# A change to a kernel

A Trainium2 kernel in raw Bass. Each change is traced through the code before it is run; then its result is given, and at the end why.

## The inputs

From the reference program:

~~~python
kernel_name = 'mk_seq_preln_d1_jaxref_r8_b95a69'
~~~

The reference program's inputs, by name, type and shape:

~~~text
L0_attn_x: float32 [4, 512, 128]
L0_attn_ln_g: float32 [128]
L0_attn_ln_b: float32 [128]
L0_attn_W_in: float32 [128, 512]
L0_attn_conv_w: float32 [256, 4]
L0_attn_conv_b: float32 [256]
L0_attn_W_xp: float32 [256, 40]
L0_attn_W_dt: float32 [8, 256]
L0_attn_b_dt: float32 [256]
L0_attn_A_log: float32 [256, 16]
L0_attn_D_param: float32 [256]
L0_attn_W_out: float32 [256, 128]
L0_attn_res_scale: float32 [1]
L0_ffn_t_emb: float32 [4, 128]
L0_ffn_sw1: float32 [128, 256]
L0_ffn_sb1: float32 [256]
L0_ffn_sw3: float32 [128, 256]
L0_ffn_sb3: float32 [256]
L0_ffn_sw2: float32 [256, 128]
L0_ffn_sb2: float32 [128]
L0_ffn_w1: float32 [8, 128, 128]
L0_ffn_b1: float32 [8, 128]
L0_ffn_w2: float32 [8, 128, 128]
L0_ffn_b2: float32 [8, 128]
~~~

## The kernel

This version passes the check below. Parts that the changes do not touch are left out, as marked.

~~~python
import concourse.bass as bass
from concourse import mybir
from contextlib import ExitStack
SEQS, T, D = 4, 512, 128
E, N, R, TAPS = 256, 16, 8, 4
HALF = 2
CH = T // 128
EXPERTS, CLASS = 8, T // 8
HID = 256
VECS = 2 + 5 * HALF + EXPERTS
VECS1 = 2 + 2 * HALF
EPS = 1e-5
KEEP = T + TAPS - 1
PAIRS = N // 2
UNITS = SEQS * N
LATE, JOBS = SEQS - 1, SEQS + 1
ROWS_KEPT, DRIVES, HCS, BANKS = 5, 3, 3, 2
LEAD = 2
MERGED = N * LATE
FLOOR, RESET = 1e-28, 1e32
ON_POOL, LATE_POOL = (1, 5, 10, 13), (1, 5, 9, 13)
VIA_RING = (2, 3)
ROW_DT, ROWS = 2 * N, 2 * N + R
FIRST = {
# ... lines 25 to 33 left out
EARLY = {
# ... lines 35 to 37 left out
    "DVE": {0: [("tr1", 1)], 42: [("bt", 0)]},
    "ACT": {1: [("sp1", 0)], 3: [("u", 1)], 4: [("cols2", 0)], 5: [("tr1", 2), ("diag", 0)], 9: [("tr1", 3)], 11: [("xres", 0)],
            12: [("bias", 0)], 13: [("e2h", 0)], 14: [("z", 1)], 16: [("xres", 1)], 33: [("xres", 2)], 40: [("fo", 0)], 48: [("xres", 3)]},
    "POOL": {2: [("wdt1", 0)], 43: [("x1b", 1)]}, "SP": {42: [("store", 0)]},
}
MOVED = [(s, 0) for s in ("fo0", "fo1", "fo2", "bt", "fo", "store")] + [("x1b", 1), ("y0", 0)]
PROJ = {
    "PE": {0: ["u0a"], 1: ["u0b"], 2: ["u1a", "u1b"], 5: ["xd"], 6: ["z0", "z1"], 8: ["dt0", "dt1"]},
    "ACT": {2: ["u"], 5: ["xd"], 6: ["z"], 8: ["sp"]},
    "DVE": {},
    "POOL": {10: ["wdt0"], 12: ["wdt1"]},
    "SP": {6: ["bc_out"]},
}
FFN = {
    "PE": {4: ["wo"], 8: ["tr2"], 10: ["s0", "s1"], 11: ["g0", "g1"], 13: ["eu0", "eu1"], 16: ["fo0", "fo1", "fo2"], 21: ["bt"]},
    "ACT": {7: ["xn2"], 8: ["tr2"], 10: ["s"], 12: ["g"], 14: ["eu"], 17: ["fo"]},
    "DVE": {-8: ["y0"], 0: ["y1"], 5: ["wo", "ln2"], 22: ["bt"]},
    "POOL": {6: ["fac2"], 8: ["x1b"], 14: ["hs"]},
    "SP": {22: ["store"]},
}
TAIL = {
    "PE": {1: [("wo", 2)], 2: [("hot", 8), ("bt", 1)], 4: [("tr2", 2)], 5: [("s0", 2), ("s1", 2)], 6: [("g0", 2), ("g1", 2)],
           8: [("eu0", 2), ("eu1", 2)], 9: [("hot", 8), ("wo", 3)], 10: [("fo0", 2)], 11: [("fo1", 2), ("fo2", 2)], 12: [("tr2", 3)],
           13: [("bt", 2), ("sh", 3)], 14: [("eh", 3), ("gh", 3)]},
    "ACT": {3: [("xn2", 2)], 4: [("tr2", 2)], 5: [("s", 2)], 7: [("g", 2)], 8: [("eu", 2)], 11: [("xn2", 3)],
            12: [("fo", 2), ("tr2", 3)], 13: [("silu", 3), ("sh", 3), ("gelu", 3)], 14: [("eh", 3), ("silu", 4)]},
    "DVE": {0: [("y1", 2)], 2: [("wo", 2), ("ln2", 2)], 3: [("bt", 1)], 4: [("y0", 3)], 8: [("y1", 3)], 10: [("wo", 3), ("ln2", 3)],
            12: [("y2", 3)], 13: [("bt", 2)], 15: [("gh", 3)]},
    "POOL": {2: [("fac2", 2)], 7: [("x1b", 2)], 8: [("hs", 2)], 10: [("fac2", 3)], 14: [("x1b", 3)]},
    "SP": {4: [("store", 1)], 14: [("store", 2)]},
}
LAST = {
    "PE": [("acc", 3), ("wo", 4), ("fo0", 3), ("fo1", 3), ("fo2", 3), ("hot", 5), ("tr2", 4), ("hot", 4), ("sh", 4), ("gh", 4), ("eh", 4), ("bt", 3),
           ("fo0", 4), ("fo1", 4), ("fo2", 4), ("bt", 4)],
    "ACT": [("fo", 3), ("tr2", 4), ("sh", 4), ("gelu", 4), ("eh", 4), ("fo", 4), ("store", 4)],
    "DVE": [("y3", 3), ("wo", 4), ("ln2", 4), ("xn2", 4), ("gh", 4), ("bt", 3), ("bt", 4)],
    "POOL": [("fac2", 4), ("x1b", 4)],
    "SP": [("store", 3), ("store", 4)],
}
SPARE = ("gh", "eh", "fo")
TAKES = {"u0a": ["u0"], "u1a": ["u1"], "fo0": ["fo"],
         **{s: [s] for s in ("trA", "trB", "cA", "cB0", "xdA", "xdB", "dtA", "dtB", "cols", "cols2", "bias", "tr1", "z0", "z1", "xd", "dt0", "dt1", "row0", "row1", "row2", "row3", "wo", "tr2", "s0", "s1", "g0",
                             "g1", "eu0", "eu1", "sh", "gh", "eh", "bt")}}
FILLS = {"cB1": ["cB1"], "u0b": ["u0"], "u1b": ["u1"], "fo2": ["fo"], **{s: v for s, v in TAKES.items() if s not in ("u0a", "u1a", "fo0")}}
def on_pool(g):
    return g % N in (ON_POOL if g < N * LATE else LATE_POOL)
def multiplied(g):
    return sum(on_pool(i) == on_pool(g) for i in range(g + 1))
def parts(g):
    b, n = divmod(g, N)
    if b < LATE:
        hf, p = divmod(n, PAIRS)
        return b, hf, 2 * p, 2, 0
    part, q = divmod(n, 4)
    return b, part % 2, 4 * q, 4, T // 2 * (part // 2)
def length(b):
    return PAIRS if b < LATE else PAIRS // 2
def added(q):
    return PAIRS * min(q + 1, 2 * LATE) + PAIRS // 2 * max(q + 1 - 2 * LATE, 0)
def seq_of(j):
    return min(j, LATE)
def chunks(j):
    return range(CH) if j < LATE else range(CH // 2 * (j - LATE), CH // 2 * (j - LATE + 1))
def chunks_to(j):
    return sum(len(chunks(i)) for i in range(j + 1))
def early_half(s):
    at = T // 2 if "B" in s else 0
    return slice(at, at + T // 2)
def merged(g):
    return g >= MERGED
def stretches(b):
    return 0 if not merged(N * b) else 2 if b == LATE else 1
def tokens_of(j):
    return slice(128 * chunks(j).start, 128 * chunks(j).stop)
def added_after(g):
    if on_pool(g):
        return []
    if g == UNITS - 2:
        return [g - 1, g]
    return [g, g - 1] if g % length(g // N) and on_pool(g - 1) else [g]
ENDS = [added(q) for q in range(2 * LATE + 4)]
TURN = {g: i for i, g in enumerate(a for g in range(UNITS) for a in added_after(g))}
# ... lines 120 to 135 left out
def numbers(steps, spare=()):
    names = [(name, item[1]) for item in order("PE")
             if item[0] in steps and (item[0] != "tr1" or item[1] in VIA_RING) for name in steps[item[0]]]
    names = [(name, b) for name, b in names if b < JOBS - 1 or name not in spare]
    return {name: u for u, name in enumerate(names)}
def experts_of(j):
    return [(11 * j + 7919 * k) % EXPERTS for k in range(2)]
def classes_of(e):
    first, second = [j for j in range(8) if e in experts_of(j)]
    return slice(first, second + 1, second - first)
def build(nc, x, ln_g, ln_b, W_in, conv_w, conv_b, W_xp, W_dt, b_dt, A_log, D_param, W_out, res_scale,
          sw1, sb1, sw3, sb3, sw2, sb2, w1, b1, w2, b2, route, out):
    f32 = mybir.dt.float32
    ALU, ACT = mybir.AluOpType, mybir.ActivationFunctionType
    USES, FILLED = numbers(TAKES, SPARE), numbers(FILLS)
    bc_scratch = nc.dram_tensor("bc_scratch", (SEQS, 2, N, T), f32, kind="Internal").ap()
    with ExitStack() as ctx:
        def sb(name, shape, dt=f32):
            return ctx.enter_context(nc.sbuf_tensor(name, shape, dt))
        def ps(name, shape):
            return ctx.enter_context(nc.psum_tensor(name, shape, f32))
        def sem(name):
            return ctx.enter_context(nc.semaphore(name))
        ident, zeros = sb("ident", [128, 128]), sb("zeros", [128, 128])
# ... lines 160 to 170 left out
        w_out = sb("w_out", [128, HALF, D])
        d_diag = sb("d_diag", [128, HALF, 128])
        rs_col = sb("rs_col", [128, 1])
# ... lines 174 to 180 left out
        xin = sb("xin", [128, SEQS, CH, D])
        stat1, stat2 = sb("stat1", [128, SEQS, CH, 6]), sb("stat2", [128, SEQS, CH, 6])
        mv1, mv2 = sb("mv1", [128, SEQS, CH, 2]), sb("mv2", [128, SEQS, CH, 2])
        both, inv1, scale_r, shift_r, inv2 = (
            sb(n, [128, SEQS, CH]) for n in ("both", "inv1", "scale_r", "shift_r", "inv2"))
# ... lines 186 to 196 left out
        w_e2, yg = sb("w_e2", [128, EXPERTS, 128]), sb("yg", [128, HALF, T])
        x1, x1b = sb("x1", [128, CH, D]), sb("x1b", [128, CH, D])
        xn2, xT = sb("xn2", [128, CH, D]), sb("xT", [128, T])
# ... lines 200 to 203 left out
        xn = [hs1[:, b].rearrange("p (c d) -> p c d", c=CH) for b in range(2)]
        xn += [he[:, CH * b:CH * b + CH] for b in range(2)]
        fo = hs1[:, 0]
        res = sb("res", [128, 2, CH, D])
        yacc = ps("yacc", [128, T])
        decay = ps("decay", [128, ROWS_KEPT, T])
        bank = [ps(f"bank{i}", [128, T]) for i in range(BANKS)]
        tap_banks = decay[:, 3:5, :]
        taps = tap_banks.rearrange("p b t -> p (b t)").rearrange("p (e k) -> p e k", k=TAPS)
        spare = {"cB1": decay[:, 0], "gh": decay[:, 1], "eh": decay[:, 0], "fo": decay[:, 2]}
        x_in = [sem(f"x_in{b}") for b in range(SEQS)]
        in_vecs, in_vecs2, in_w_in, in_w_mid, in_w_scan, in_w_ffn = (
            sem(n) for n in ("in_vecs", "in_vecs2", "in_w_in", "in_w_mid", "in_w_scan", "in_w_ffn"))
        const_ok, pad_ok, zero_ok, conv_ok, xpw_ok = (sem(n) for n in ("const_ok", "pad_ok", "zero_ok", "conv_ok", "xpw_ok"))
        a_ok, aneg_ok, e2h_ok, bias_ok, cols_ok = (sem(n) for n in ("a_ok", "aneg_ok", "e2h_ok", "bias_ok", "cols_ok"))
        end_ok, end_pool_ok, decay_at_ok, cols2_ok, diag_ok, early_ok, route_ok = sem("end_ok"), sem("end_pool_ok"), sem("decay_at_ok"), sem("cols2_ok"), sem("diag_ok"), sem("early_ok"), sem("route_ok")
        stat1_ok, mv1_ok, fac1_ok, facr_ok, stat2_ok, mv2_ok, fac2_ok, var1_ok = (
            sem(n) for n in ("stat1_ok", "mv1_ok", "fac1_ok", "facr_ok", "stat2_ok", "mv2_ok", "fac2_ok", "var1_ok"))
        pool_chain, in_taps, taps_ok, dt_half_ok, u2_half_ok = sem("pool_chain"), sem("in_taps"), sem("taps_ok"), sem("dt_half_ok"), sem("u2_half_ok")
        xn_ok, xres_ok, xnT_ok, u2_ok = (sem(n) for n in ("xn_ok", "xres_ok", "xnT_ok", "u2_ok"))
        small_ok, bc_out = sem("small_ok"), sem("bc_out")
        b_in, c_in = ([sem(f"{n}_in{i}") for i in range(PAIRS)] for n in ("b", "c"))
        dt_ok, wdt_ok = sem("dt_ok"), sem("wdt_ok")
        gz_ok = [sem(f"gz_ok{i}") for i in range(2)]
        filled = sem("filled")
        freed = [sem(f"freed{i}") for i in range(BANKS)]
        decay_ok, drive0_ok, drive_ok, scan_ok, hc_ok, hcp_ok, yacc_ok = (
            sem(n) for n in ("decay_ok", "drive0_ok", "drive_ok", "scan_ok", "hc_ok", "hcp_ok", "yacc_ok"))
        yg_ok, x1_ok, x1b_ok, xn2_ok, xT_ok = (sem(n) for n in ("yg_ok", "x1_ok", "x1b_ok", "xn2_ok", "xT_ok"))
        hs1_ok, gs_ok, hs_ok, he_ok, fo_ok, res_ok = (sem(n) for n in ("hs1_ok", "gs_ok", "hs_ok", "he_ok", "fo_ok", "res_ok"))
        stored = [sem(f"stored{i}") for i in range(2)]
        def tokens(v):
            return v.rearrange("(c p) d -> p c d", c=CH)
        def of_class(v):
            return v.rearrange("p (j i) -> p j i", j=8)
        def half_he(j, e):
            at = 64 * (EXPERTS * (j - LATE) + e)
            return he[:, :, :].rearrange("p e i -> p (e i)")[:, at:at + 64]
        def weigh(eng, on, b, hf):
            eng.wait_ge(dt_ok, 2 * b + hf + 1)
            eng.wait_ge(u2_ok, 2 * (b + 1))
            if b >= 2:
                eng.wait_ge(scan_ok, 2 * (N * (b - 2) + PAIRS * (hf + 1)))
            out, in0, in1, cuts = wdt[:, b % 2, hf], dt[:, b % 2, hf], u2[:, b % 2, hf], stretches(b)
            if cuts:
                out, in0, in1 = (v.rearrange("p (s t) -> p s t", s=cuts) for v in (out, in0, in1))
                on.tensor_tensor(out=out[:, :, 0], in0=dt_at[:, hf, 0:cuts], in1=in1[:, :, 0], op=ALU.mult)
                out, in0, in1 = out[:, :, 1:], in0[:, :, 1:], in1[:, :, 1:]
            on.tensor_tensor(out=out, in0=in0, in1=in1, op=ALU.mult).then_inc(wdt_ok, 1)
        def store(eng, j, jj):
            at, cs, b = slice(64 * jj, 64 * jj + 64), slice(chunks(j).start, chunks(j).stop), seq_of(j)
            eng.dma_start(tokens(out[b])[at, cs], res[at, b % 2, cs]).then_inc(stored[b % 2], 16)
        def drives(g):
            return g
        def kept(r):
            return decay[:, r % ROWS_KEPT, :]
        def product(g):
            return hcp if on_pool(g) else hc[:, (multiplied(g) - 1) % HCS]
        def by_state(v, states):
            return v.rearrange("p k t -> p (k t)").rearrange("p (n t) -> p n t", n=states)
        def rows(g, k):
            b, hf, n0, states, t0 = parts(g)
            return bcbc[:, n0:n0 + states, k, t0:t0 + 2 * T // states]
        block = ctx.enter_context(nc.Block())
        @block.sync
        def _(sp):
            for b in range(SEQS):
                for jj in range(2):
                    sp.dma_start(xin[64 * jj:64 * jj + 64, b], tokens(x[b])[64 * jj:64 * jj + 64]).then_inc(x_in[b], 16)
                if b == 0:
                    sp.dma_start(w_in[:, :], W_in).then_inc(in_w_in, 16)
# ... lines 275 to 279 left out
            sp.dma_start(route_sb[:, :, :], route).then_inc(in_w_ffn, 16)
            sp.dma_start(w_out[:, :, :], W_out.rearrange("(h p) d -> p h d", p=128)).then_inc(in_w_ffn, 16)
            sp.dma_start(w_s1[:, :], sw1).then_inc(in_w_ffn, 16)
            sp.dma_start(w_s3[:, :], sw3).then_inc(in_w_ffn, 16)
            sp.dma_start(w_s2[:, :, :], sw2.rearrange("(h p) d -> p h d", p=128)).then_inc(in_w_ffn, 16)
            sp.dma_start(w_e1[:, :, :], w1.rearrange("e c h -> c e h")).then_inc(in_w_ffn, 16)
            sp.dma_start(w_e2[:, :, :], w2.rearrange("e h c -> h e c")).then_inc(in_w_ffn, 16)
            sp.dma_start(rs_col[:, :], res_scale.partition_broadcast(128)).then_inc(in_w_ffn, 16)
            def rows_in(b, p, k):
                sp.dma_start(bcbc[:, 2 * p:2 * p + 2, k, :],
                             bc_scratch[b, k, 2 * p:2 * p + 2].partition_broadcast(128)).then_inc((b_in, c_in)[k][p], 16)
            def load_bc(b, p):
                if b >= 1:
                    g = N * (b - 1) + PAIRS + p
                    sp.wait_ge(drive_ok, drives(g))
                    sp.wait_ge(hcp_ok if on_pool(g) else hc_ok, multiplied(g))
                for k in range(2):
                    rows_in(b, p, k)
# ... lines 298 to 324 left out
            def link(ins):
                chain[0] += 1
                ins.then_inc(pool_chain, 1)
                pool.wait_ge(pool_chain, chain[0])
# ... lines 329 to 427 left out
        def _(act):
# ... lines 429 to 435 left out
            def full(step, b):
                act.wait_ge(filled, FILLED[step, b] + 1)
                if (step, b) not in USES:
                    return spare[step], None
                u = USES[step, b]
                return bank[u % BANKS], u % BANKS
            def free(k):
                if k is not None:
                    act.sem_inc(freed[k], 1)
            def exp_set():
                nc.scalar.preload_act_table_set("exp_and_others")
# ... lines 447 to 466 left out
            def silu_u(hf, b):
                m, k = full(f"u{hf}", b)
                if b >= 2:
                    act.wait_ge(yg_ok, 2 * (b - 1))
                fn(u2[:, b % 2, hf], m[:, :], ACT.Silu, bias=cb_col[:, hf:hf + 1]).then_inc(u2_ok, 1)
                act.wait_ge(u2_ok, 2 * b + hf + 1)
                act.sem_inc(freed[k], 1)
            def silu_z(hf, b):
                m, k = full(f"z{hf}", b)
                if b >= 2:
                    act.wait_ge(yg_ok, 2 * (b - 1))
                fn(gz[:, b % 2, hf], m[:, :], ACT.Silu).then_inc(gz_ok[b % 2], 1)
                act.wait_ge(gz_ok[b % 2], 2 * (b // 2) + hf + 1)
                act.sem_inc(freed[k], 1)
# ... lines 481 to 493 left out
            def silu_set():
                nc.scalar.preload_act_table_set("silu_and_others")
            def softplus_set():
                nc.scalar.preload_act_table_set("softplus")
            for item in order("ACT"):
# ... lines 499 to 519 left out
                elif s == "cols":
                    m, k = full(s, b)
                    fn(cols[:, 0:VECS1], m[:, 0:VECS1], ACT.Identity).then_inc(cols_ok, 1)
                    act.wait_ge(cols_ok, 1)
                    act.sem_inc(freed[k], 1)
                elif s == "cols2":
                    act.wait_ge(in_w_ffn, 16 * 10)
                    fn(route_i[:, :, :], route_sb[:, :, :].rearrange("e c (jj i) -> e i (c jj)", jj=2)[:, 0:CLASS // 4, :],
                       ACT.Identity).then_inc(route_ok, 1)
                    m, k = full(s, b)
                    fn(cols[:, VECS1:VECS], m[:, 0:VECS - VECS1], ACT.Identity).then_inc(cols2_ok, 1)
                    act.wait_ge(cols2_ok, 1)
                    act.sem_inc(freed[k], 1)
                elif s == "bias":
                    m, k = full(s, b)
                    fn(bias_tok[:, :], m[:, 0:D], ACT.Identity).then_inc(bias_ok, 1)
                    act.wait_ge(bias_ok, 1)
                    act.sem_inc(freed[k], 1)
                elif s == "diag":
                    act.wait_ge(cols2_ok, 1)
                    for hf in range(HALF):
                        fn(d_diag[:, hf], ident[:, :], ACT.Identity, scale=d_col[:, hf:hf + 1]).then_inc(diag_ok, 1)
                elif s == "e2h":
                    act.wait_ge(in_w_ffn, 16 * 10)
                    fn(w_e2h[:, :, :], w_e2[:, :, :], ACT.Identity, scale=0.5).then_inc(e2h_ok, 1)
                elif s == "a_exp":
                    act.wait_ge(in_w_scan, 16)
                    fn(a_exp[:, :, :], a_log[:, :, :], ACT.Exp).then_inc(a_ok, 1)
                elif s == "tr1":
                    m, k = full("tr1", b)
                    act.wait_ge(xnT_ok, b + 1)
                    fn(xnT[:, b, TAPS - 1:], m[:, :], ACT.Identity, scale=g_col, bias=b_col).then_inc(xnT_ok, 1)
                    act.wait_ge(xnT_ok, b + 2)
                    act.sem_inc(freed[k], 1)
                elif s == "xres":
                    act.wait_ge(facr_ok, 1)
                    act.wait_ge(xn_ok, b + 2)
                    for c in range(CH):
                        fn(xin[:, b, c, :], xin[:, b, c, :], ACT.Identity, scale=scale_r[:, b, c:c + 1],
                           bias=shift_r[:, b, c:c + 1]).then_inc(xres_ok, 1)
                elif s in ("trA", "trB"):
                    m, k = full(s, b)
                    at = early_half(s)
                    fn(xnT[:, b, TAPS - 1 + at.start:TAPS - 1 + at.stop], m[:, at], ACT.Identity, scale=g_col, bias=b_col).then_inc(xnT_ok, 1)
                    act.wait_ge(xnT_ok, 1 if s == "trA" else 2)
                    act.sem_inc(freed[k], 1)
# ... lines 566 to 595 left out
                elif s in ("sp1", "sp"):
                    softplus_set()
                    for hf in range(HALF):
                        if s == "sp" or hf == 1:
                            softplus(hf, b)
                    exp_set()
                    if b == LATE:
                        for hf in range(HALF):
                            act.wait_ge(dt_ok, 2 * b + hf + 1)
                            fn(decay_at[:, hf, :], a_neg[:, hf, :], ACT.Exp, scale=dt_at[:, hf, 1:2]).then_inc(decay_at_ok, 1)
                elif s == "xd":
                    m, k = full(s, b)
                    fn(small[0:ROWS, b % 2], m[0:ROWS, :], ACT.Identity).then_inc(small_ok, 1)
                    act.wait_ge(small_ok, b + 2)
                    act.sem_inc(freed[k], 1)
                elif s == "xn2":
                    j, b = b, seq_of(b)
                    act.wait_ge(fac2_ok, j + 1)
                    if j >= 1:
                        act.wait_ge(xT_ok, j)
                        act.wait_ge(hs_ok, 2 * j)
                    for c in chunks(j):
                        fn(xn2[:, c, :], x1[:, c, :], ACT.Identity, scale=inv2[:, b, c:c + 1],
                           bias=shift2[:, b, c:c + 1]).then_inc(xn2_ok, 1)
                elif s == "tr2":
                    m, k = full(s, b)
                    at = tokens_of(b)
                    fn(of_class(xT[:, at]), m[:, at].rearrange("p (i j) -> p j i", j=8), ACT.Identity).then_inc(xT_ok, 1)
                    act.wait_ge(xT_ok, b + 1)
                    act.sem_inc(freed[k], 1)
                elif s == "s":
                    silu_set()
                    for hf in range(HALF):
                        m, k = full(f"s{hf}", b)
                        fn(hs1[:, hf], m[:, :], ACT.Silu, bias=sb1_col[:, hf:hf + 1]).then_inc(hs1_ok, 1)
                        if hf == 1:
                            exp_set()
                        act.wait_ge(hs1_ok, 2 * b + hf + 1)
                        act.sem_inc(freed[k], 1)
                elif s == "sh":
# ... lines 636 to 649 left out
                elif s == "g":
                    for hf in range(HALF):
                        m, k = full(f"g{hf}", b)
                        if b >= 1:
                            act.wait_ge(hs_ok, 2 * b)
                        fn(gs[hf], m[:, :], ACT.Identity, bias=sb3_col[:, hf:hf + 1]).then_inc(gs_ok, 1)
                        act.wait_ge(gs_ok, 2 * b + hf + 1)
                        act.sem_inc(freed[k], 1)
# ... lines 658 to 669 left out
                elif s == "fo":
                    m, k = full(s, b)
                    at = tokens_of(b)
                    fn(fo[:, at].rearrange("p (i j) -> p i j", j=8), m[:, at].rearrange("p (j i) -> p i j", j=8),
                       ACT.Identity).then_inc(fo_ok, 1)
                    act.wait_ge(fo_ok, b + 1)
                    free(k)
        @block.tensor
        def _(pe):
            mm = nc.tensor.matmul
            def take(step, b):
                if (step, b) not in USES:
                    return spare[step]
                u = USES[step, b]
                if u >= BANKS:
                    pe.wait_ge(freed[u % BANKS], u // BANKS)
                return bank[u % BANKS]
            def taken(step, b):
                return bank[USES[step, b] % BANKS] if (step, b) in USES else spare[step]
# ... lines 689 to 707 left out
            for item in order("PE"):
# ... lines 709 to 742 left out
                elif s == "tr1":
                    m = take(s, b) if b in VIA_RING else yacc
                    pe.wait_ge(xn_ok, b + 2)
                    for c in range(CH):
                        ins = nc.tensor.transpose(m[:, c * 128:(c + 1) * 128], xn[b][:, c, :], ident[:, :])
                    ins.then_inc(filled if b in VIA_RING else early_ok, 1)
                elif s in ("u0a", "u0b", "u1a", "u1b"):
                    hf = int(s[1])
# ... lines 751 to 756 left out
                    if s[2] == "b":
                        ins.then_inc(filled, 1)
                elif s in ("z0", "z1"):
                    m = take(s, b)
                    hf = int(s[1])
                    mm(m[:, :], w_in[:, E + hf * 128:E + (hf + 1) * 128], xnT[:, b, TAPS - 1:],
                       start=True, stop=True).then_inc(filled, 1)
                elif s == "taps":
                    pe.wait_ge(in_taps, 16)
# ... lines 766 to 768 left out
                elif s in ("trA", "trB"):
                    m, at = take(s, b), early_half(s)
                    pe.wait_ge(xn_ok, 1 if s == "trA" else 2)
                    for c in range(at.start // 128, at.stop // 128):
                        ins = nc.tensor.transpose(m[:, c * 128:(c + 1) * 128], xn[b][:, c, :], ident[:, :])
                    ins.then_inc(filled, 1)
                elif s in ("cA", "cB0", "cB1"):
                    m, at = take(s, b), early_half(s)
                    pe.wait_ge(pad_ok, 1)
                    pe.wait_ge(xnT_ok, 1 if s == "cA" else 2)
                    for i, hf in enumerate(range(HALF) if s == "cA" else [int(s[-1])]):
                        for k in range(TAPS):
                            pe.wait_ge(conv_ok, k + 1)
                            ins = mm(m[:, T // 2 * i:T // 2 * i + T // 2], w_conv[:, k, hf * 128:(hf + 1) * 128],
                                     xnT[:, b, k + at.start:k + at.stop], start=(k == 0), stop=(k == TAPS - 1))
                    ins.then_inc(filled, 1)
                elif s in ("xdA", "xdB"):
                    m, at = take(s, b), early_half(s)
                    pe.wait_ge(xpw_ok, 2 * HALF)
                    for hf in range(HALF):
# ... lines 789 to 792 left out
                        ins = mm(m[:, at], w_xp[:, hf, :], u2[:, b, hf, at], start=(hf == 0), stop=(hf == 1))
                    ins.then_inc(filled, 1)
                elif s in ("dtA", "dtB"):
                    m, at = take(s, b), early_half(s)
                    pe.wait_ge(small_ok, 1 if s == "dtA" else 2)
                    mm(m[:, at], w_dt[:, 0:128], small[:, b, at], start=True, stop=True).then_inc(filled, 1)
                elif s == "xd":
                    m = take(s, b)
                    pe.wait_ge(u2_ok, 2 * (b + 1))
                    for hf in range(HALF):
                        ins = mm(m[:, :], w_xp[:, hf, :], u2[:, b % 2, hf], start=(hf == 0), stop=(hf == 1))
                    ins.then_inc(filled, 1)
                elif s in ("dt0", "dt1"):
                    m = take(s, b)
                    hf = int(s[-1])
                    pe.wait_ge(small_ok, b + 2)
                    mm(m[:, :], w_dt[:, hf * 128:(hf + 1) * 128], small[:, b % 2],
                       start=True, stop=True).then_inc(filled, 1)
                elif s in ("row0", "row1", "row2", "row3"):
                    m = take(s, b)
                    q = (0, 1, N, N + 1)[int(s[3])]
                    mm(m[:, :], ident[:, q:q + 1].broadcast_to([128, 128]), small[:, 0, :],
                       start=True, stop=True).then_inc(filled, 1)
                elif s == "wo":
                    m = take(s, b)
                    if b < JOBS - 1:
                        pe.wait_ge(yg_ok, 2 * (b + 1))
                        for c in chunks(b):
                            for hf in range(HALF):
                                ins = mm(m[:, c * D:(c + 1) * D], yg[:, hf, c * 128:(c + 1) * 128], w_out[:, hf, :],
                                         start=(hf == 0), stop=(hf == 1))
                    else:
                        for hf in range(HALF):
                            pe.wait_ge(yg_ok, 2 * b + hf + 1)
                            for c in chunks(b):
                                ins = mm(m[:, c * D:(c + 1) * D], yg[:, hf, c * 128:(c + 1) * 128], w_out[:, hf, :],
                                         start=(hf == 0 and c == chunks(b).start), stop=(hf == 1 and c == chunks(b).stop - 1))
                    ins.then_inc(filled, 1)
                elif s == "tr2":
                    m = take(s, b)
                    pe.wait_ge(xn2_ok, chunks_to(b))
                    for c in chunks(b):
                        ins = nc.tensor.transpose(m[:, c * 128:(c + 1) * 128], xn2[:, c, :], ident[:, :])
                    ins.then_inc(filled, 1)
                elif s in ("s0", "s1", "g0", "g1"):
                    m = take(s, b)
                    hf = int(s[1])
                    pe.wait_ge(xT_ok, b + 1)
                    w = w_s1 if s[0] == "s" else w_s3
                    mm(m[:, :], w[:, hf * 128:(hf + 1) * 128], xT[:, :], start=True, stop=True).then_inc(filled, 1)
                elif s in ("sh", "gh"):
                    m = take(s, b)
                    pe.wait_ge(xT_ok, b + 1)
                    w = w_s1 if s == "sh" else w_s3
                    for hf in range(HALF):
                        ins = mm(m[:, T // 2 * hf:T // 2 * hf + T // 2], w[:, hf * 128:(hf + 1) * 128], xT[:, tokens_of(b)],
                                 start=True, stop=True)
                    ins.then_inc(filled, 1)
                elif s == "eh":
                    m = take(s, b)
                    for e in range(EXPERTS):
                        ins = mm(m[:, 64 * e:64 * e + 64].rearrange("p (k i) -> p k i", k=2), w_e1[:, e, :],
                                 of_class(xT[:, tokens_of(b)])[:, classes_of(e), :], start=True, stop=True)
                    ins.then_inc(filled, 1)
                elif s in ("eu0", "eu1"):
                    m = take(s, b)
                    for i in range(4):
                        e = 4 * int(s[2]) + i
                        ins = mm(m[:, i * 128:(i + 1) * 128].rearrange("p (k i) -> p k i", k=2), w_e1[:, e, :],
                                 of_class(xT[:, :])[:, classes_of(e), :], start=True, stop=True)
                    ins.then_inc(filled, 1)
                elif s == "fo0":
                    m = take("fo", b)
# ... lines 866 to 868 left out
                elif s in ("fo1", "fo2"):
# ... lines 870 to 878 left out
                    if s == "fo2":
                        ins.then_inc(filled, 1)
                elif s == "bt":
                    m = take(s, b)
                    pe.wait_ge(fo_ok, b + 1)
                    for c in chunks(b):
                        ins = nc.tensor.transpose(m[:, c * 128:(c + 1) * 128], fo[:, c * 128:(c + 1) * 128], ident[:, :])
                    ins.then_inc(filled, 1)
        @block.vector
        def _(dve):
            v = nc.vector
            def full(step, b):
                dve.wait_ge(filled, FILLED[step, b] + 1)
                if (step, b) not in USES:
                    return spare[step], None
                u = USES[step, b]
                return bank[u % BANKS], u % BANKS
            def free(k):
                if k is not None:
                    dve.sem_inc(freed[k], 1)
            def stats(src, stat, mv, stat_ok, mv_ok, b, cs, done):
                for c in cs:
                    v.bn_stats(out=stat[:, b, c, :], in_=src[:, c, :]).then_inc(stat_ok, 1)
                for i, c in enumerate(cs):
                    dve.wait_ge(stat_ok, done + i + 1)
                    v.bn_aggr(out=mv[:, b, c, :], in_=stat[:, b, c, :]).then_inc(mv_ok, 1)
                dve.wait_ge(mv_ok, done + len(cs))
            def gate(s, b):
                q, hf = 2 * b + int(s[1]), int(s[1]) % 2
                dve.wait_ge(yacc_ok, added(q))
                dve.wait_ge(gz_ok[b % 2], 2 * (b // 2) + hf + 1)
                if b >= 1:
                    dve.wait_ge(x1_ok, b)
                at, src = slice(0, T), yacc[:, :]
                if b == LATE:
                    at = slice(T // 2 * (int(s[1]) // 2), T // 2 * (int(s[1]) // 2) + T // 2)
                    src = yacc[:, 0:T // 2]
                v.tensor_tensor(out=yg[:, hf, at], in0=src, in1=gz[:, b % 2, hf, at], op=ALU.mult).then_inc(yg_ok, 1)
            v.memset(small[:, :, :], 0.0).then_inc(zero_ok, 1)
            v.memset(w_xp[:, :, :], 0.0).then_inc(zero_ok, 1)
            v.memset(w_dt[:, :], 0.0).then_inc(zero_ok, 1)
            for item in order("DVE"):
                s, b = item[0], item[1]
                if s == "unit":
                    g = item[1]
                    b, hf, n0, states, t0 = parts(g)
                    hs_out = h_sb if on_pool(g) else hc[:, HCS - 1]
                    hs_row = [hs_out[:, k] if on_pool(g) or g == 0 else kept(2 * g + k) for k in range(2)]
# ... lines 927 to 932 left out
                    if merged(g) and together:
                        dve.wait_ge(decay_ok, 2 * g + 2)
                        src = decay[:, at:at + 2].rearrange("p k t -> p (k t)")
                        v.tensor_tensor_scan(h_sb[:, :, :].rearrange("p k t -> p (k t)") if on_pool(g) else src, src,
                                             drive[:, g % DRIVES].rearrange("p k t -> p (k t)"), 0.0,
                                             ALU.mult, ALU.add).then_inc(scan_ok, 2)
                    else:
                        for k in range(2):
# ... lines 941 to 944 left out
                            v.tensor_tensor_scan(hs_row[k], kept(r), drive[:, g % DRIVES, k], 0.0,
                                                 ALU.mult, ALU.add).then_inc(scan_ok, 1)
                    if g == PAIRS + 1:
                        gate("y0", 0)
                    if b == LATE and t0 == 0 and not on_pool(g):
                        dve.wait_ge(scan_ok, 2 * g + 2)
                        dve.wait_ge(decay_at_ok, hf + 1)
                        for k in range(2):
                            ns = slice(n0 + 2 * k, n0 + 2 * k + 2)
                            ins = v.tensor_tensor(out=h_end[:, hf, ns], in0=hs_row[k].rearrange("p (n t) -> p n t", n=2)[:, :, T // 2 - 1],
                                                  in1=decay_at[:, hf, ns], op=ALU.mult)
                        ins.then_inc(end_ok, 1)
                    if on_pool(g):
                        continue
                    dve.wait_ge(scan_ok, 2 * g + 2)
                    if g == 0:
                        for k in range(2):
                            m, j = full(f"row{2 + k}", 0)
                            v.tensor_tensor(out=product(g)[:, k], in0=hs_out[:, k], in1=m[:, :], op=ALU.mult).then_inc(freed[j], 1)
                        dve.wait_ge(freed[j], USES["row3", 0] // BANKS + 1)
                        dve.sem_inc(hc_ok, 1)
                        continue
# ... lines 967 to 972 left out
                    if g < UNITS - 1 and together:
                        v.tensor_tensor(out=by_state(product(g), states), in0=by_state(decay[:, at:at + 2], states), in1=rows(g, 1),
                                        op=ALU.mult).then_inc(hc_ok, 1)
                        continue
                    for k in range(2):
# ... lines 978 to 983 left out
                elif s == "ln1":
                    dve.wait_ge(x_in[b], 32)
                    stats(xin[:, b], stat1, mv1, stat1_ok, mv1_ok, b, range(CH), CH * b)
                    v.tensor_scalar(both[:, b, :], mv1[:, b, :, 1], 1.0 + EPS, EPS * EPS, ALU.mult, ALU.add).then_inc(var1_ok, 1)
                    v.tensor_scalar(inv1[:, b, :], mv1[:, b, :, 1], EPS, None, ALU.add).then_inc(var1_ok, 1)
                elif s == "w_conv":
                    k = b
                    dve.wait_ge(in_w_in, 16)
                    dve.wait_ge(taps_ok, 1)
                    v.tensor_tensor(out=w_conv[:, k, :], in0=w_in[:, 0:E], in1=taps[:, :, k], op=ALU.mult).then_inc(conv_ok, 1)
                elif s == "w_xp":
                    dve.wait_ge(in_w_mid, 32)
# ... lines 996 to 999 left out
                elif s == "a_neg":
                    dve.wait_ge(a_ok, 1)
                    v.tensor_scalar(a_neg[:, :, :], a_exp[:, :, :], FLOOR, -1.0, ALU.max, ALU.mult).then_inc(aneg_ok, 1)
                elif s in ("xn", "xnA", "xnB"):
                    dve.wait_ge(fac1_ok, b + 1)
# ... lines 1005 to 1012 left out
                    dve.sem_inc(freed[k], 1)
                elif s in ("wdtA", "wdtB"):
                    dve.wait_ge(dt_half_ok if s == "wdtA" else dt_ok, 1)
                    dve.wait_ge(u2_ok, 2)
                    at = early_half(s)
                    ins = v.tensor_tensor(out=wdt[:, b, 0, at], in0=dt[:, b, 0, at], in1=u2[:, b, 0, at], op=ALU.mult)
                    if s == "wdtB":
                        ins.then_inc(wdt_ok, 1)
                elif s == "tr1":
                    dve.wait_ge(cols_ok, 1)
                    dve.wait_ge(early_ok, b)
                    v.tensor_scalar(xnT[:, b, TAPS - 1:], yacc[:, :], g_col, b_col, ALU.mult, ALU.add).then_inc(xnT_ok, 1)
                elif s == "xn2":
                    j, b = b, seq_of(b)
                    dve.wait_ge(fac2_ok, j + 1)
                    for c in chunks(j):
                        v.tensor_scalar(xn2[:, c, :], x1[:, c, :], mv2[:, b, c, 0:1], inv2[:, b, c:c + 1],
                                        ALU.subtract, ALU.mult).then_inc(xn2_ok, 1)
                elif s == "drive":
                    dve.wait_ge(wdt_ok, 1)
                    for k in range(2):
                        m, j = full(f"row{k}", 0)
                        v.tensor_tensor(out=drive[:, 0, k], in0=wdt[:, 0, 0], in1=m[:, :], op=ALU.mult).then_inc(drive0_ok, 1)
                        dve.wait_ge(drive0_ok, k + 1)
                        dve.sem_inc(freed[j], 1)
                elif s in ("y0", "y1", "y2", "y3"):
                    gate(s, b)
                elif s == "wo":
                    m, k = full(s, b)
                    j, b = b, seq_of(b)
                    cs, at = slice(chunks(j).start, chunks(j).stop), tokens_of(j)
                    dve.wait_ge(xres_ok, CH * (b + 1))
                    if 1 <= j <= LATE:
                        dve.wait_ge(xn2_ok, chunks_to(j - 1))
                        dve.wait_ge(x1b_ok, j)
                    v.scalar_tensor_tensor(out=x1[:, cs, :].rearrange("p c d -> p (c d)"), in0=m[:, at], scalar=rs_col[:, :],
                                           in1=xin[:, b, cs].rearrange("p c d -> p (c d)"),
                                           op0=ALU.mult, op1=ALU.add).then_inc(x1_ok, 1)
                    dve.wait_ge(x1_ok, j + 1)
                    dve.sem_inc(freed[k], 1)
                elif s == "ln2":
                    stats(x1, stat2, mv2, stat2_ok, mv2_ok, seq_of(b), chunks(b), chunks_to(b - 1))
                elif s == "gh":
                    m, k = full(s, b)
                    for hf in range(HALF):
                        dve.wait_ge(hs1_ok, 2 * b + hf + 1)
                        v.scalar_tensor_tensor(out=hs1[:, hf, tokens_of(b)], in0=m[:, T // 2 * hf:T // 2 * hf + T // 2],
                                               scalar=sb3_col[:, hf:hf + 1], in1=hs1[:, hf, tokens_of(b)],
                                               op0=ALU.add, op1=ALU.mult).then_inc(hs_ok, 1)
                    if k is not None:
                        dve.wait_ge(hs_ok, 2 * b + 2)
                        dve.sem_inc(freed[k], 1)
                elif s == "bt":
                    m, k = full(s, b)
                    j, b = b, seq_of(b)
                    cs, at = slice(chunks(j).start, chunks(j).stop), tokens_of(j)
                    dve.wait_ge(x1b_ok, j + 1)
                    if b >= 2:
                        dve.wait_ge(stored[b % 2], 32 * (b // 2))
                    v.scalar_tensor_tensor(out=res[:, b % 2, cs].rearrange("p c d -> p (c d)"), in0=m[:, at], scalar=0.5,
                                           in1=x1b[:, cs, :].rearrange("p c d -> p (c d)"),
                                           op0=ALU.mult, op1=ALU.add).then_inc(res_ok, 1)
                    dve.wait_ge(res_ok, j + 1)
                    dve.sem_inc(freed[k], 1)
_INS = ['L0_attn_x', 'L0_attn_ln_g', 'L0_attn_ln_b', 'L0_attn_W_in', 'L0_attn_conv_w', 'L0_attn_conv_b',
# ... lines 1078 to 1080 left out
def kernel(**inputs):
# ... lines 1082 to 1087 left out
    for name in _INS:
        a = _np.ascontiguousarray(inputs[name])
        arrays[f"in_{name}_dram"] = a
        args.append(nc.dram_tensor(f"in_{name}_dram", a.shape, _mybir.dt.from_np(a.dtype), kind="ExternalInput").ap())
    route = _np.zeros((EXPERTS + 1, CH, 128), _np.float32)
    for j in range(8):
        at = slice(64 * (j % 2), 64 * (j % 2) + 64)
# ... lines 1095 to 1098 left out
    args.append(nc.dram_tensor("route_dram", route.shape, _mybir.dt.float32, kind="ExternalInput").ap())
    args.append(nc.dram_tensor("out_0_dram", (SEQS, T, D), _mybir.dt.float32, kind="ExternalOutput").ap())
# ... lines 1101 to 1104 left out
~~~

## The check

Each version is built for the chip and then run in the instruction-level simulator with its race detector on. The run must end, and the outputs must be finite and agree with the reference within bounds. A version can fail by a data race, a semaphore race, a deadlock, NaN or inf, wrong values, a read of memory that it has not written, or a refusal by the build. The simulator fills memory that was never written with NaN and refuses most reads of bytes that still belong to an earlier tile. The race detector takes semaphore waits and drains, with what follows from them, as order. Queue order serves between TensorE's matmuls and transposes, except in the row-tile case below; on another engine it does not order a compute instruction's write after an earlier compute instruction's read, whatever the distance. It also counts as data races, when nothing orders them, two engines on one PSUM bank and 32-partition quadrant, reads included; two matmuls from different row tiles of one tiling mode into one bank and quadrant; and two Pool instructions in which different Q7 cores both read or both write the same 16 partitions, the cores being counted from each operand's start partition. A wait on an engine's compute instruction covers its earlier compute instructions. Most reads of SBUF or PSUM bytes last written under another tensor's name are refused, padding included.

## Change 1, to the kernel above

~~~diff
--- before.py
+++ after.py
@@ -50,8 +50,8 @@
 }
 FFN = {
     "PE": {4: ["wo"], 8: ["tr2"], 10: ["s0", "s1"], 11: ["g0", "g1"], 13: ["eu0", "eu1"], 16: ["fo0", "fo1", "fo2"], 21: ["bt"]},
-    "ACT": {7: ["xn2"], 8: ["tr2"], 10: ["s"], 12: ["g"], 14: ["eu"], 17: ["fo"]},
-    "DVE": {-8: ["y0"], 0: ["y1"], 5: ["wo", "ln2"], 22: ["bt"]},
+    "ACT": {5: ["wo"], 7: ["xn2"], 8: ["tr2"], 10: ["s"], 12: ["g"], 14: ["eu"], 17: ["fo"]},
+    "DVE": {-8: ["y0"], 0: ["y1"], 5: ["ln2"], 22: ["bt"]},
     "POOL": {6: ["fac2"], 8: ["x1b"], 14: ["hs"]},
     "SP": {22: ["store"]},
 }
@@ -59,9 +59,9 @@
     "PE": {1: [("wo", 2)], 2: [("hot", 8), ("bt", 1)], 4: [("tr2", 2)], 5: [("s0", 2), ("s1", 2)], 6: [("g0", 2), ("g1", 2)],
            8: [("eu0", 2), ("eu1", 2)], 9: [("hot", 8), ("wo", 3)], 10: [("fo0", 2)], 11: [("fo1", 2), ("fo2", 2)], 12: [("tr2", 3)],
            13: [("bt", 2), ("sh", 3)], 14: [("eh", 3), ("gh", 3)]},
-    "ACT": {3: [("xn2", 2)], 4: [("tr2", 2)], 5: [("s", 2)], 7: [("g", 2)], 8: [("eu", 2)], 11: [("xn2", 3)],
+    "ACT": {2: [("wo", 2)], 3: [("xn2", 2)], 4: [("tr2", 2)], 5: [("s", 2)], 7: [("g", 2)], 8: [("eu", 2)], 10: [("wo", 3)], 11: [("xn2", 3)],
             12: [("fo", 2), ("tr2", 3)], 13: [("silu", 3), ("sh", 3), ("gelu", 3)], 14: [("eh", 3), ("silu", 4)]},
-    "DVE": {0: [("y1", 2)], 2: [("wo", 2), ("ln2", 2)], 3: [("bt", 1)], 4: [("y0", 3)], 8: [("y1", 3)], 10: [("wo", 3), ("ln2", 3)],
+    "DVE": {0: [("y1", 2)], 2: [("ln2", 2)], 3: [("bt", 1)], 4: [("y0", 3)], 8: [("y1", 3)], 10: [("ln2", 3)],
             12: [("y2", 3)], 13: [("bt", 2)], 15: [("gh", 3)]},
     "POOL": {2: [("fac2", 2)], 7: [("x1b", 2)], 8: [("hs", 2)], 10: [("fac2", 3)], 14: [("x1b", 3)]},
     "SP": {4: [("store", 1)], 14: [("store", 2)]},
@@ -69,8 +69,8 @@
 LAST = {
     "PE": [("acc", 3), ("wo", 4), ("fo0", 3), ("fo1", 3), ("fo2", 3), ("hot", 5), ("tr2", 4), ("hot", 4), ("sh", 4), ("gh", 4), ("eh", 4), ("bt", 3),
            ("fo0", 4), ("fo1", 4), ("fo2", 4), ("bt", 4)],
-    "ACT": [("fo", 3), ("tr2", 4), ("sh", 4), ("gelu", 4), ("eh", 4), ("fo", 4), ("store", 4)],
-    "DVE": [("y3", 3), ("wo", 4), ("ln2", 4), ("xn2", 4), ("gh", 4), ("bt", 3), ("bt", 4)],
+    "ACT": [("wo", 4), ("fo", 3), ("tr2", 4), ("sh", 4), ("gelu", 4), ("eh", 4), ("fo", 4), ("store", 4)],
+    "DVE": [("y3", 3), ("ln2", 4), ("xn2", 4), ("gh", 4), ("bt", 3), ("bt", 4)],
     "POOL": [("fac2", 4), ("x1b", 4)],
     "SP": [("store", 3), ("store", 4)],
 }
@@ -216,7 +216,7 @@
             sem(n) for n in ("in_vecs", "in_vecs2", "in_w_in", "in_w_mid", "in_w_scan", "in_w_ffn"))
         const_ok, pad_ok, zero_ok, conv_ok, xpw_ok = (sem(n) for n in ("const_ok", "pad_ok", "zero_ok", "conv_ok", "xpw_ok"))
         a_ok, aneg_ok, e2h_ok, bias_ok, cols_ok = (sem(n) for n in ("a_ok", "aneg_ok", "e2h_ok", "bias_ok", "cols_ok"))
-        end_ok, end_pool_ok, decay_at_ok, cols2_ok, diag_ok, early_ok, route_ok = sem("end_ok"), sem("end_pool_ok"), sem("decay_at_ok"), sem("cols2_ok"), sem("diag_ok"), sem("early_ok"), sem("route_ok")
+        end_ok, end_pool_ok, decay_at_ok, cols2_ok, diag_ok, early_ok, route_ok, wout_ok = sem("end_ok"), sem("end_pool_ok"), sem("decay_at_ok"), sem("cols2_ok"), sem("diag_ok"), sem("early_ok"), sem("route_ok"), sem("wout_ok")
         stat1_ok, mv1_ok, fac1_ok, facr_ok, stat2_ok, mv2_ok, fac2_ok, var1_ok = (
             sem(n) for n in ("stat1_ok", "mv1_ok", "fac1_ok", "facr_ok", "stat2_ok", "mv2_ok", "fac2_ok", "var1_ok"))
         pool_chain, in_taps, taps_ok, dt_half_ok, u2_half_ok = sem("pool_chain"), sem("in_taps"), sem("taps_ok"), sem("dt_half_ok"), sem("u2_half_ok")
@@ -537,6 +537,7 @@
                     act.sem_inc(freed[k], 1)
                 elif s == "diag":
                     act.wait_ge(cols2_ok, 1)
+                    fn(w_out[:, :, :], w_out[:, :, :], ACT.Identity, scale=rs_col[:, :]).then_inc(wout_ok, 1)
                     for hf in range(HALF):
                         fn(d_diag[:, hf], ident[:, :], ACT.Identity, scale=d_col[:, hf:hf + 1]).then_inc(diag_ok, 1)
                 elif s == "e2h":
@@ -611,12 +612,24 @@
                 elif s == "xn2":
                     j, b = b, seq_of(b)
                     act.wait_ge(fac2_ok, j + 1)
+                    act.wait_ge(x1_ok, j + 1)
                     if j >= 1:
                         act.wait_ge(xT_ok, j)
                         act.wait_ge(hs_ok, 2 * j)
                     for c in chunks(j):
                         fn(xn2[:, c, :], x1[:, c, :], ACT.Identity, scale=inv2[:, b, c:c + 1],
                            bias=shift2[:, b, c:c + 1]).then_inc(xn2_ok, 1)
+                elif s == "wo":
+                    m, k = full(s, b)
+                    cs = slice(chunks(b).start, chunks(b).stop)
+                    act.wait_ge(stat2_ok, chunks_to(b))
+                    if 1 <= b <= LATE:
+                        act.wait_ge(x1b_ok, b)
+                        act.wait_ge(xn2_ok, chunks_to(b - 1))
+                    fn(x1[:, cs, :].rearrange("p c d -> p (c d)"), m[:, tokens_of(b)], ACT.Identity).then_inc(x1_ok, 1)
+                    if b < JOBS - 1:
+                        act.wait_ge(x1_ok, b + 1)
+                        act.sem_inc(freed[k], 1)
                 elif s == "tr2":
                     m, k = full(s, b)
                     at = tokens_of(b)
@@ -814,19 +827,16 @@
                     mm(m[:, :], ident[:, q:q + 1].broadcast_to([128, 128]), small[:, 0, :],
                        start=True, stop=True).then_inc(filled, 1)
                 elif s == "wo":
-                    m = take(s, b)
-                    if b < JOBS - 1:
-                        pe.wait_ge(yg_ok, 2 * (b + 1))
+                    m, seq = take(s, b), seq_of(b)
+                    cs = slice(chunks(b).start, chunks(b).stop)
+                    pe.wait_ge(xres_ok, CH * (seq + 1))
+                    pe.wait_ge(wout_ok, 1)
+                    mm(m[:, tokens_of(b)], ident[:, :], xin[:, seq, cs].rearrange("p c d -> p (c d)"), start=True, stop=False)
+                    for hf in range(HALF):
+                        pe.wait_ge(yg_ok, 2 * (b + 1) if b < JOBS - 1 else 2 * b + hf + 1)
                         for c in chunks(b):
-                            for hf in range(HALF):
-                                ins = mm(m[:, c * D:(c + 1) * D], yg[:, hf, c * 128:(c + 1) * 128], w_out[:, hf, :],
-                                         start=(hf == 0), stop=(hf == 1))
-                    else:
-                        for hf in range(HALF):
-                            pe.wait_ge(yg_ok, 2 * b + hf + 1)
-                            for c in chunks(b):
-                                ins = mm(m[:, c * D:(c + 1) * D], yg[:, hf, c * 128:(c + 1) * 128], w_out[:, hf, :],
-                                         start=(hf == 0 and c == chunks(b).start), stop=(hf == 1 and c == chunks(b).stop - 1))
+                            ins = mm(m[:, c * D:(c + 1) * D], yg[:, hf, c * 128:(c + 1) * 128], w_out[:, hf, :],
+                                     start=False, stop=(hf == 1 and c == chunks(b).stop - 1))
                     ins.then_inc(filled, 1)
                 elif s == "tr2":
                     m = take(s, b)
@@ -908,7 +918,7 @@
                 dve.wait_ge(yacc_ok, added(q))
                 dve.wait_ge(gz_ok[b % 2], 2 * (b // 2) + hf + 1)
                 if b >= 1:
-                    dve.wait_ge(x1_ok, b)
+                    dve.wait_ge(filled, FILLED["wo", b - 1] + 1)
                 at, src = slice(0, T), yacc[:, :]
                 if b == LATE:
                     at = slice(T // 2 * (int(s[1]) // 2), T // 2 * (int(s[1]) // 2) + T // 2)
@@ -1025,9 +1035,13 @@
                 elif s == "xn2":
                     j, b = b, seq_of(b)
                     dve.wait_ge(fac2_ok, j + 1)
+                    m, k = full("wo", j)
+                    dve.wait_ge(x1_ok, j + 1)
                     for c in chunks(j):
-                        v.tensor_scalar(xn2[:, c, :], x1[:, c, :], mv2[:, b, c, 0:1], inv2[:, b, c:c + 1],
+                        v.tensor_scalar(xn2[:, c, :], m[:, c * D:(c + 1) * D], mv2[:, b, c, 0:1], inv2[:, b, c:c + 1],
                                         ALU.subtract, ALU.mult).then_inc(xn2_ok, 1)
+                    dve.wait_ge(xn2_ok, chunks_to(j))
+                    dve.sem_inc(freed[k], 1)
                 elif s == "drive":
                     dve.wait_ge(wdt_ok, 1)
                     for k in range(2):
@@ -1037,21 +1051,8 @@
                         dve.sem_inc(freed[j], 1)
                 elif s in ("y0", "y1", "y2", "y3"):
                     gate(s, b)
-                elif s == "wo":
-                    m, k = full(s, b)
-                    j, b = b, seq_of(b)
-                    cs, at = slice(chunks(j).start, chunks(j).stop), tokens_of(j)
-                    dve.wait_ge(xres_ok, CH * (b + 1))
-                    if 1 <= j <= LATE:
-                        dve.wait_ge(xn2_ok, chunks_to(j - 1))
-                        dve.wait_ge(x1b_ok, j)
-                    v.scalar_tensor_tensor(out=x1[:, cs, :].rearrange("p c d -> p (c d)"), in0=m[:, at], scalar=rs_col[:, :],
-                                           in1=xin[:, b, cs].rearrange("p c d -> p (c d)"),
-                                           op0=ALU.mult, op1=ALU.add).then_inc(x1_ok, 1)
-                    dve.wait_ge(x1_ok, j + 1)
-                    dve.sem_inc(freed[k], 1)
                 elif s == "ln2":
-                    stats(x1, stat2, mv2, stat2_ok, mv2_ok, seq_of(b), chunks(b), chunks_to(b - 1))
+                    stats(full("wo", b)[0][:, :].rearrange("p (c d) -> p c d", c=CH), stat2, mv2, stat2_ok, mv2_ok, seq_of(b), chunks(b), chunks_to(b - 1))
                 elif s == "gh":
                     m, k = full(s, b)
                     for hf in range(HALF):
~~~

### Trace

1. The diff, hunk by hunk.
 - FFN, TAIL and LAST: "wo" moves from DVE to ACT for jobs 0 to 4; "ln2" stays on DVE.
 - Semaphores: `wout_ok` is new.
 - ACT "diag": scales `w_out` in place by `rs_col`.
 - ACT "xn2": gains a wait on `x1_ok`.
 - ACT "wo": new; copies a bank to `x1`, and frees the bank for jobs 0 to 3.
 - PE "wo": an identity matmul of `xin` opens the group, and the `w_out` matmuls accumulate.
 - Gate: waits on `filled` instead of `x1_ok`.
 - DVE "xn2" (job 4): reads the bank and frees it.
 - DVE "wo": removed.
 - DVE "ln2": reads the bank.

2. Scaling of `w_out`. The old value was rs * (yg @ w_out) + xin. The new one is (yg @ (rs * w_out)) + ident @ xin. `rs_col` comes from `res_scale.partition_broadcast(128)`, so every partition holds the same scalar and scaling by contraction row gives the same product. Are both operands loaded by then? "cols2" on ACT waits `in_w_ffn` for 160, and "diag" follows it and waits `cols2_ok`. Eight of those DMAs are printed, the `rs_col` one last; lines 275 to 279 are left out, so the full count of ten is not shown. "e2h" uses the same threshold for `w_e2`. The only printed readers of `w_out` are the PE "wo" matmuls, now behind `wout_ok` >= 1. An ACT activation with a [128,1] scale, SBUF to SBUF, is legal, and each element is read once and written in place.

3. PE accumulation. Job 0: the identity matmul covers columns 0:512 with start=True, one 2 KiB bank. Then hf 0 adds chunks 0 to 3 and hf 1 adds chunks 0 to 3, all start=False. Does a later slice overwrite? By the Trainium skill's PSUM page, the first matmul clears the bank's bits and sets those of the columns it writes; later ones without the flag add where the bit is set. All 512 are set. Job 3 opens 0:256 and adds chunks 0 and 1; job 4 opens 256:512 and adds chunks 2 and 3. No other start falls inside a group. The same page says last_mm acts as 0x0, so on the chip a single stop at the end changes nothing. The operands are 128x128 and 128x512 fp32, within the limit.

4. Is `xin` final when PE reads it? "xres" increments four times per sequence, and PE waits CH * (seq + 1): 4 for job 0, 12 for job 2, 16 for jobs 3 and 4. ACT issues xres 3 in EARLY slot 48, before wo 3. The printed code has no later writer of `xin`. This read is ordered.

5. The `yg` wait. Jobs 0 to 3 wait 2*(b+1): 2, 4, 6, 8. Job 4 waits 9, then 10. The gates give two increments each for sequences 0 to 2 and four for sequence 3, 10 in all. These values match.

6. Gate: may DVE overwrite `yg` before PE has read it? Sequence 1 waits FILLED["wo",0]+1; sequence 3 waits FILLED["wo",2]+1. The `filled` increment sits on the last matmul of that job, which covers earlier ones in PE order. Within sequence 3, y2 and y3 write columns 256:512 while job 3 reads 0:256, so they do not overlap. PE has wo 2 in TAIL slot 1 and DVE has y0 3 in slot 4, so there is no backward dependence. The dropped `x1_ok` wait guarded only that buffer among the printed lines.

7. Two engines on one bank. DVE "ln2" calls `full("wo", b)`, then one bn_stats per chunk reads it, each with an increment of `stat2_ok`. ACT "wo" waits `stat2_ok` >= chunks_to(b): 4 for job 0, 12 for job 2, 14 for job 3, 16 for job 4. That is the last bn_stats of the job, so DVE's reads are complete before ACT reads. bn_aggr touches only `stat2` and `mv2` in SBUF. In job 4 DVE returns to the bank in "xn2", after `dve.wait_ge(x1_ok, j + 1)` = 5, ACT's fifth write. The readers never overlap. VectorE may read fp32 from PSUM, and each instruction has one PSUM input.

8. Freeing. Jobs 0 to 3: ACT waits `x1_ok` b+1, then increments `freed[k]`; that follows `stat2_ok`, hence DVE's reads too. Job 4: ACT does not free; DVE waits `xn2_ok` >= 16, then frees. That is one increment per use. PE's `take` for tr2 4, two uses after wo 4 (fo 3 lies between), needs this increment. DVE reaches xn2 4 once fac2 4 and ACT wo 4 are done, and neither needs tr2 4.

9. Writes to `x1`. Job 1 overwrites what job 0's xn2 and x1b read: the waits are `x1b_ok` >= 1 and `xn2_ok` >= 4. Job 3 waits 3 and 12. Job 4 writes chunks 2 and 3, last read by job 2, and ACT already passed those waits in job 3. DVE no longer reads `x1`. ACT xn2 now waits `x1_ok` >= j+1; fac2 rests only on statistics.

10. Pool's "x1b" is a further reader of `x1`. Formerly `mv2_ok` implied that `x1` was written, since DVE waited `x1_ok` before its statistics. Now statistics precede the write. Whether x1b waits on `x1_ok` itself lies in lines 329 to 427, left out. No missing wait can be shown from the printed lines.

11. Chunk indexing. `full("wo", b)[0]` viewed as p c d gives chunk c columns 128c to 128c+127, which is where PE writes it; job 4 uses chunks 2 and 3. `m[:, c * D:(c + 1) * D]` in xn2 agrees, and `mv2[:, b, c]` uses sequence 3. Values of `x1` and the bank are the same.

12. Deadlock. ACT wo in slot 5 waits on DVE ln2 in slot 5; ln2 needs the PE fill from slot 4. `order` and the unit body are partly left out, so whether ACT emits the decay that the same DVE slot needs before its extras cannot be read. In TAIL, ACT wo 3 (slot 10) needs x1b 2 (slot 7), ahead of it. In LAST, PE wo 4 needs its bank's earlier user, eh 3, freed in TAIL slot 14, before ACT wo 4. DVE ln2 4 follows y3 3, which needs acc 3, issued before wo 4; ACT fo 3 after wo 4 holds nothing that these need. No cycle appears.

13. Weighing. No printed fault was found. Three places remain unseen: the full count of ten `in_w_ffn` DMAs (step 2), Pool's wait for x1b (a data race if absent) and the order inside an ACT slot (a hang if adverse). The riskiest new access is ACT's and DVE's shared reading of the wo bank, closed by `act.wait_ge(stat2_ok, chunks_to(b))` and, for job 4, `dve.wait_ge(x1_ok, j + 1)`. The forecast is a pass.

Verdict before the run: it passes the check (chance of passing: 76 in 100).

### Result

The version passed the check. It also gave the right result on a Trainium2 chip.

## Why change 1 passed

A near version failed with a data race:

~~~text
PsumBankConflict: PSUM bank conflict (core 0): Activation READ(bank1) and the earlier DVE READ(bank1) both use PSUM bank 7, partitions 0-31, and nothing orders them: the earlier instruction is DVE instruction #145 and engine Activation is only synchronized with DVE instructions through #141.
Prior Instruction I-2467 : DVE BNStats out=[dt.float32@stat2_set+18:[[96, 128], [1, 6]]] in=[dt.float32@bank1_set+384:[[512, 128], [1, 128]]]  update:S[stat2_ok]++1
Current Instruction I-841 : ACT Activation wait:S[filled]>=31 out=[dt.float32@x1_set:[[512, 128], [1, 512]]] in=[dt.float32@bank1_set:[[512, 128], [1, 512]], 0, 1, 0] func=ActivationFunctionType.Identity  update:S[x1_ok]++1
~~~

From that version to this one:

~~~diff
--- before.py
+++ after.py
@@ -623,4 +623,5 @@
                     m, k = full(s, b)
                     cs = slice(chunks(b).start, chunks(b).stop)
+                    act.wait_ge(stat2_ok, chunks_to(b))
                     if 1 <= b <= LATE:
                         act.wait_ge(x1b_ok, b)
@@ -629,5 +630,4 @@
                     if b < JOBS - 1:
                         act.wait_ge(x1_ok, b + 1)
-                        act.wait_ge(mv2_ok, chunks_to(b))
                         act.sem_inc(freed[k], 1)
                 elif s == "tr2":
@@ -1037,8 +1037,8 @@
                     dve.wait_ge(fac2_ok, j + 1)
                     m, k = full("wo", j)
+                    dve.wait_ge(x1_ok, j + 1)
                     for c in chunks(j):
                         v.tensor_scalar(xn2[:, c, :], m[:, c * D:(c + 1) * D], mv2[:, b, c, 0:1], inv2[:, b, c:c + 1],
                                         ALU.subtract, ALU.mult).then_inc(xn2_ok, 1)
-                    dve.wait_ge(x1_ok, j + 1)
                     dve.wait_ge(xn2_ok, chunks_to(j))
                     dve.sem_inc(freed[k], 1)
~~~

The easiest place to break is the shared bank. After the change, both DVE `ln2` and ACT `wo` read the bank that PE `wo` filled, and both are released by the same `filled` count. `act.wait_ge(stat2_ok, chunks_to(b))` keeps them apart: it asks for 4, 8, 12, 14 and 16, the count after each job's last `bn_stats`.

The near version had no such wait before the ACT read. Its message names DVE BNStats writing `stat2_set+18` from `bank1_set+384`, which is sequence 0, chunk 3, so job 0. It is unordered with the ACT Identity of 512 columns into `x1_set`, which waited only `filled` >= 31. Its `mv2_ok` wait stood after the ACT read and protected only the release of the bank.

For job 4, DVE reads the bank again in `xn2`. `dve.wait_ge(x1_ok, j + 1)` now stands before those reads instead of after them. The near version also lacked that order, but its message reports the job 0 pair, so no run shown tests the job 4 pair alone.

The rule that two engines may not read one bank and quadrant unordered comes from the message, and the Trainium skill's PSUM page says the same, reads included.

The sums hold because the identity matmul with `start=True` covers all the job's columns before the `start=False` matmuls add to them.

The trace in hindsight. Step 7 decided it, and step 13 named the same access and both closing waits. The counts 4, 12, 14 and 16 of `stat2_ok`, the ten `yg_ok` increments and the eight printed `in_w_ffn` DMAs recount correctly. Step 2 left the other two DMAs open, step 10 left Pool's wait in x1b open, and step 12 left the order inside an ACT slot open; all three rested on left-out lines. The pass shows no detected race on `x1` in Pool's x1b and no hang, without showing which hidden line orders them.

To carry over. When a change makes a second engine read a PSUM bank that another engine already reads, check that a wait on the first reader's last read stands before the second read, not merely before the bank is released.
